# A change to a kernel

A Trainium2 kernel in Tile for eight cores. Each change is traced through the code before it is run; then its result is given, and at the end why.

## The inputs

From the reference program:

~~~python
kernel_name = 'mk_adj_preln_d4_adj_64_1af81e'
~~~

The reference program's inputs, by name, type and shape, before any split over the cores:

~~~text
x: bfloat16 [4096, 64]
adj: bfloat16 [4096, 4096]
L0_gnn_r: bfloat16 [1]
L0_gnn_w_att: bfloat16 [128, 1]
L0_gnn_b_att: bfloat16 [1]
L1_gnn_W: bfloat16 [128, 64]
L1_gnn_b: bfloat16 [64]
L2_gnn_W: bfloat16 [2, 128, 64]
L3_gnn_weight: bfloat16 [64, 64]
L3_gnn_bias: bfloat16 [64]
~~~

## The kernel

This version passes the check below.

~~~python
import contextlib
import concourse.bass as bass
from concourse import mybir
from concourse.masks import make_identity
F32 = mybir.dt.float32
BF = mybir.dt.bfloat16
I16 = mybir.dt.int16
ALU = mybir.AluOpType
AF = mybir.ActivationFunctionType
AX = mybir.AxisListType.X
GROUPS = [list(range(8))]
K = 84
BIG = 1.0e9
TMAX = 0.9999998807907104
ATMAX2 = 16.635532333438686
YMIN = 1.0e-7
FLOOR = 5.0e-8
PSC = 2.0 ** -20
def input_shard_spec():
    rows = (("core_a", "core_b", "hbm"), None)
    return {"adj": rows, "x": rows}
def kernel(tc, ins, outs):
    nc = tc.nc
    x, adj = ins["x"], ins["adj"]
    out = outs[0]
    V, A, G, PE = nc.vector, nc.scalar, nc.gpsimd, nc.tensor
    def load_table(set_id):
        A.add_instruction(mybir.InstLoadActFuncSet(
            name=nc.get_next_instruction_name(), engine=mybir.EngineType.Activation,
            ins=[], outs=[], act_func_set_id=set_id))
    with tc.sbuf_pool(name="cst", bufs=1) as cst, tc.sbuf_pool(name="wrk", bufs=2) as wrk, \
            contextlib.ExitStack() as es, \
            tc.manual_schedule(engines={mybir.EngineType.Activation, mybir.EngineType.PE}):
        stp = es.enter_context(tc.sbuf_pool(name="stp", bufs=1))
        def ct(shape, dt, name):
            return cst.tile(shape, dt, name=name)
        def bc(ap, n=4, d=64):
            return ap.unsqueeze(2).broadcast_to([128, n, d])
        xo = ct([128, 4, 64], BF, "xo")
        nc.sync.dma_start(out=xo[:], in_=x.rearrange("(s p) d -> p s d", p=128))
        rb = ct([128, 1], BF, "rb")
        nc.scalar.dma_start(out=rb[:], in_=ins["L0_gnn_r"][:].partition_broadcast(128))
        wat = ct([128, 128], BF, "wat")
        nc.scalar.dma_start(out=wat[:], in_=ins["L0_gnn_w_att"][:, 0].partition_broadcast(128))
        bb = ct([128, 1], BF, "bb")
        nc.sync.dma_start(out=bb[:], in_=ins["L0_gnn_b_att"][:].partition_broadcast(128))
        load_table(6)
        idn = ct([128, 128], BF, "idn")
        make_identity(nc, idn[:])
        epsv = ct([128, 1], F32, "epsv")
        V.memset(epsv[:], 1e-5)
        lnb = ct([128, 1], F32, "lnb")
        V.memset(lnb[:], 1.0e-25)
        def s4(name):
            return ct([128, 4], F32, name)
        def s1(name):
            return ct([128, 1], F32, name)
        rf = s1("rf")
        V.tensor_copy(out=rf[:], in_=rb[:])
        bf = s1("bf")
        V.tensor_copy(out=bf[:], in_=bb[:])
        c = s1("c")
        V.tensor_tensor(out=c[:], in0=rf[:], in1=rf[:], op=ALU.mult)
        V.reciprocal(out=c[:], in_=c[:])
        nc_ = s1("nc_")
        V.tensor_scalar(out=nc_[:], in0=c[:], scalar1=-1.0, scalar2=None, op0=ALU.mult)
        c2 = s1("c2")
        V.tensor_scalar(out=c2[:], in0=c[:], scalar1=2.0, scalar2=None, op0=ALU.mult)
        rabs = s1("rabs")
        V.scalar_tensor_tensor(out=rabs[:], in0=rf[:], scalar=-1.0, in1=rf[:], op0=ALU.mult, op1=ALU.max)
        sc = s1("sc")
        V.reciprocal(out=sc[:], in_=rabs[:])
        lsc = s1("lsc")
        A.activation(out=lsc[:], in_=sc[:], func=AF.Ln)
        nlsc = s1("nlsc")
        V.tensor_scalar(out=nlsc[:], in0=lsc[:], scalar1=-1.0, scalar2=None, op0=ALU.mult)
        lmx = s1("lmx")
        V.tensor_scalar(out=lmx[:], in0=rabs[:], scalar1=1.0 - 0.004, scalar2=None, op0=ALU.mult)
        A.activation(out=lmx[:], in_=lmx[:], func=AF.Ln)
        JT = ct([128, 8, 512], BF, "JT")
        V.memset(JT[:], 0.0)
        IT = ct([128, 4, 512], BF, "IT")
        V.memset(IT[:], 0.0)
        jn = stp.tile([128, 4, K], BF, name="jn")
        G.memset(jn[:], 0.0)
        G.memset(jn[:, :, 76:79], 1.0)
        gn32 = ct([128, 4, 34], F32, "gn")
        G.memset(gn32[:], 0.0)
        gn = gn32[:].bitcast(BF)
        IN = stp.tile([128, 4, 4, K], BF, name="IN")
        G.memset(IN[:], 0.0)
        G.memset(IN[:, 3, :, 81:84], 1.0)
        sm = s4("sm")
        V.tensor_reduce(out=sm[:], in_=xo[:], axis=AX, op=ALU.add)
        V.tensor_scalar(out=sm[:], in0=sm[:], scalar1=-1.0 / 64, scalar2=None, op0=ALU.mult)
        xc = stp.tile([128, 4, 64], F32, name="xc")
        V.tensor_tensor(out=xc[:], in0=xo[:], in1=bc(sm[:]), op=ALU.add)
        sq = stp.tile([128, 4, 64], F32, name="sq")
        V.tensor_tensor(out=sq[:], in0=xc[:], in1=xc[:], op=ALU.mult)
        s2 = s4("s2")
        V.tensor_reduce(out=s2[:], in_=sq[:], axis=AX, op=ALU.add)
        A.activation(out=s2[:], in_=s2[:], func=AF.Ln, scale=1.0 / 64, bias=epsv[:])
        rstd = s4("rstd")
        A.activation(out=rstd[:], in_=s2[:], func=AF.Exp, scale=-0.5)
        h = gn[:, :, 0:64]
        V.scalar_tensor_tensor(out=h, in0=xc[:], scalar=0.0, in1=bc(rstd[:]), op0=ALU.max, op1=ALU.mult)
        V.tensor_tensor(out=sq[:], in0=h, in1=h, op=ALU.mult)
        ybb = ct([128, 4, 3], F32, "ybb")
        y2 = ybb[:, :, 0]
        V.tensor_reduce(out=ybb[:, :, 0:1], in_=sq[:], axis=AX, op=ALU.add)
        G.tensor_copy(out=jn[:, :, 0:64], in_=h)
        ly = s4("ly")
        V.tensor_scalar(out=ly[:], in0=y2, scalar1=1e-15, scalar2=None, op0=ALU.max)
        A.activation(out=ly[:], in_=ly[:], func=AF.Ln)
        nn = s4("nn")
        A.activation(out=nn[:], in_=ly[:], func=AF.Exp, scale=0.5)
        tau = s4("tau")
        A.activation(out=tau[:], in_=ly[:], func=AF.Exp, scale=-0.5)
        bj = s4("bj")
        V.tensor_scalar(out=bj[:], in0=y2, scalar1=nc_[:], scalar2=1.0, op0=ALU.mult, op1=ALU.add)
        sgn = ct([128, 4, 2], F32, "sgn")
        pos, neg = sgn[:, :, 0], sgn[:, :, 1]
        V.tensor_scalar(out=pos, in0=bj[:], scalar1=0.0, scalar2=None, op0=ALU.is_ge)
        V.tensor_scalar(out=neg, in0=bj[:], scalar1=0.0, scalar2=None, op0=ALU.is_lt)
        babs = s4("babs")
        V.scalar_tensor_tensor(out=babs[:], in0=bj[:], scalar=-1.0, in1=bj[:], op0=ALU.mult, op1=ALU.max)
        V.tensor_scalar(out=babs[:], in0=babs[:], scalar1=FLOOR, scalar2=None, op0=ALU.max)
        V.tensor_scalar(out=nn[:], in0=nn[:], scalar1=sc[:], scalar2=TMAX, op0=ALU.mult, op1=ALU.min)
        lp = s4("lp")
        A.activation(out=lp[:], in_=nn[:], func=AF.Ln, bias=1.0)
        lm = s4("lm")
        A.activation(out=lm[:], in_=nn[:], func=AF.Ln, scale=-1.0, bias=1.0)
        load_table(2)
        rbabs = gn32[:, :, 33]
        V.reciprocal(out=rbabs, in_=babs[:])
        g1 = s4("g1")
        V.tensor_scalar(out=g1[:], in0=y2, scalar1=c[:], scalar2=1.0, op0=ALU.mult, op1=ALU.add)
        V.tensor_copy(out=gn[:, :, 64], in_=g1[:])
        V.tensor_tensor(out=gn[:, :, 65], in0=g1[:], in1=gn[:, :, 64], op=ALU.subtract)
        pr = stp.tile([128, 2, 4, 64], BF, name="pr")
        lr = ct([128, 2, 4], F32, "lr")
        for a in range(2):
            V.tensor_tensor(out=pr[:, a], in0=h, in1=wat[:, 64 * a:64 * a + 64].unsqueeze(1).broadcast_to([128, 4, 64]), op=ALU.mult)
        V.tensor_reduce(out=lr[:], in_=pr[:], axis=AX, op=ALU.add)
        V.tensor_tensor(out=ybb[:, :, 1:3], in0=sgn[:], in1=bc(babs[:], 4, 2), op=ALU.mult)
        def split3(E, src, dst, cols, n, tag):
            a, m, l = cols
            r = ct([128, 4, n], F32, "sp" + tag)
            E.tensor_copy(out=dst[:, :, a:a + n], in_=src)
            E.tensor_tensor(out=r[:], in0=src, in1=dst[:, :, a:a + n], op=ALU.subtract)
            E.tensor_copy(out=dst[:, :, m:m + n], in_=r[:])
            E.tensor_tensor(out=dst[:, :, l:l + n], in0=r[:], in1=dst[:, :, m:m + n], op=ALU.subtract)
        split3(V, ybb[:], jn, (64, 67, 70), 3, "y")
        V.tensor_copy(out=jn[:, :, 73:75], in_=jn[:, :, 64:65].broadcast_to([128, 4, 2]))
        V.tensor_copy(out=jn[:, :, 75:76], in_=jn[:, :, 67:68])
        V.tensor_copy(out=jn[:, :, 79:81], in_=sgn[:])
        V.tensor_tensor(out=lp[:], in0=lp[:], in1=lm[:], op=ALU.subtract)
        V.tensor_scalar(out=lp[:], in0=lp[:], scalar1=rabs[:], scalar2=0.5, op0=ALU.mult, op1=ALU.mult)
        V.tensor_tensor(out=tau[:], in0=tau[:], in1=lp[:], op=ALU.mult)
        V.tensor_tensor(out=lr[:], in0=lr[:], in1=tau[:].unsqueeze(1).broadcast_to([128, 2, 4]), op=ALU.mult)
        split3(V, lr[:, 1, :].unsqueeze(2), jn, (81, 82, 83), 1, "r")
        jt = stp.tile([K, 512], BF, name="jt")
        GN32 = ct([128, 8, 4, 34], F32, "GN")
        GN = GN32[:].bitcast(BF)
        adjT = ct([128, 32, 512], BF, "adjT")
        with tc.psum_pool(name="pst", bufs=1) as pst:
            pt = pst.tile([K, 4, 128], BF, name="pt")
            for s in range(4):
                PE.transpose(pt[:, s, :], jn[:, s, :], idn[:])
            V.tensor_copy(out=jt[:], in_=pt[:].rearrange("p a b -> p (a b)"))
            with tc.collective(replica_groups=GROUPS, shared_outs=[GN32[:], JT[0:K]], sems=2) as cc:
                rg, ra = cc.sems
                cc.remote_dma_broadcast_einops(GN32[:].rearrange("p r s f -> p r (s f)"), gn32[:].rearrange("p s f -> p (s f)"),
                                               remote_sem=rg, repeat="R p f -> S p R f")
                cc.remote_dma_broadcast_einops(JT[0:K], jt[:], remote_sem=ra, repeat="R p f -> S p R f")
                cc.wait_inc(rg, 16, acquire=[GN32[:]])
                cc.wait_inc(ra, 16, acquire=[JT[0:K]])
            G.tensor_tensor(out=jt[0:1, 0:8], in0=GN[0:1, :, 0, 0], in1=JT[0:1, :, 0], op=ALU.add)
            G.tensor_copy(out=gn[0:1, 0, 0:1], in_=jn[0:1, 0, 0:1])
            G.tensor_tensor(out=adjT[0:1, 0:32:4, 0], in0=jt[0:1, 0:8], in1=gn[0:1, 0, 0:1].broadcast_to([1, 8]), op=ALU.add)
            for q in range(8):
                nc.sync.dma_start_transpose(out=adjT[:, 4 * q:4 * q + 4, :], in_=adj[:, 512 * q:512 * q + 512])
            lown = s4("lown")
            V.tensor_scalar(out=lown[:], in0=lr[:, 0, :], scalar1=bf[:], scalar2=None, op0=ALU.add)
            split3(V, lown[:].unsqueeze(2), IN[:, 3, :, :], (76, 77, 78), 1, "l")
            kap = s4("kap")
            V.tensor_scalar(out=kap[:], in0=rbabs, scalar1=c[:], scalar2=None, op0=ALU.mult)
            km2 = s4("km2")
            V.tensor_scalar(out=km2[:], in0=kap[:], scalar1=-2.0, scalar2=None, op0=ALU.mult)
            hs = stp.tile([128, 4, 64], F32, name="hs")
            V.tensor_tensor(out=hs[:], in0=jn[:, :, 0:64], in1=bc(km2[:]), op=ALU.mult)
            V.tensor_copy(out=IN[:, 0, :, 0:64], in_=hs[:])
            V.tensor_tensor(out=IN[:, 1, :, 0:64], in0=hs[:], in1=IN[:, 0, :, 0:64], op=ALU.subtract)
            split3(V, kap[:].unsqueeze(2), IN[:, 0, :, :], (64, 73, 74), 1, "k")
            V.tensor_copy(out=IN[:, 0, :, 67:68], in_=IN[:, 0, :, 64:65])
            V.tensor_copy(out=IN[:, 0, :, 70:71], in_=IN[:, 0, :, 64:65])
            V.tensor_copy(out=IN[:, 0, :, 75:76], in_=IN[:, 0, :, 73:74])
            kx = s4("kx")
            V.tensor_tensor(out=kx[:], in0=kap[:], in1=y2, op=ALU.mult)
            split3(V, kx[:].unsqueeze(2), IN[:, 0, :, :], (76, 77, 78), 1, "x")
            V.tensor_scalar(out=IN[:, 0, :, 65:72:3], in0=neg.unsqueeze(2).broadcast_to([128, 4, 3]), scalar1=-1.0, scalar2=None, op0=ALU.mult)
            V.tensor_scalar(out=IN[:, 0, :, 66:73:3], in0=pos.unsqueeze(2).broadcast_to([128, 4, 3]), scalar1=-1.0, scalar2=None, op0=ALU.mult)
            V.tensor_scalar(out=IN[:, 2, :, 79], in0=neg, scalar1=BIG, scalar2=None, op0=ALU.mult)
            V.tensor_scalar(out=IN[:, 2, :, 80], in0=pos, scalar1=BIG, scalar2=None, op0=ALU.mult)
            for q in (3, 0, 1, 2):
                pi = pst.tile([K, 4, 128], BF, name="pi%d" % q)
                for s in range(4):
                    PE.transpose(pi[:, s, :], IN[:, q, s, :], idn[:])
                A.activation(out=IT[0:K, q, :], in_=pi[:].rearrange("p a b -> p (a b)"), func=AF.Copy)
        idn2 = ct([128, 128], BF, "idn2")
        G.tensor_scalar(out=idn2[:], in0=idn[:], scalar1=2.0, scalar2=None, op0=ALU.mult)
        onec = ct([128, 1], BF, "onec")
        G.memset(onec[:], 1.0)
        tri = ct([128, 128], BF, "tri")
        car = ct([128, 32], BF, "car")
        wbias = ct([128, 1], F32, "wbias")
        G.memset(wbias[:], 12800.0 - 32768.0)
        G.memset(tri[:], 0.0)
        G.affine_select(out=tri[:], in_=tri[:], compare_op=ALU.is_ge, fill=-128.0, base=0, pattern=[[1, 128]], channel_multiplier=-1)
        G.affine_select(out=tri[:], in_=tri[:], compare_op=ALU.not_equal, fill=32768.0, base=0, pattern=[[1, 128]], channel_multiplier=-1)
        G.memset(car[:], 0.0)
        G.affine_select(out=car[0:32, :], in_=car[0:32, :], compare_op=ALU.is_ge, fill=-128.0, base=0, pattern=[[1, 32]], channel_multiplier=-1)
        w1 = ct([64, 2, 64], BF, "w1")
        nc.scalar.dma_start(out=w1[:], in_=ins["L1_gnn_W"].rearrange("(a d) f -> d a f", a=2))
        w2 = ct([64, 2, 2, 64], BF, "w2")
        nc.scalar.dma_start(out=w2[:], in_=ins["L2_gnn_W"].rearrange("h (a d) f -> d h a f", a=2))
        w3 = ct([64, 64], BF, "w3")
        nc.scalar.dma_start(out=w3[:], in_=ins["L3_gnn_weight"][:, :])
        b1b = ct([128, 64], BF, "b1b")
        nc.scalar.dma_start(out=b1b[:], in_=ins["L1_gnn_b"][:].partition_broadcast(128))
        b3b = ct([128, 64], BF, "b3b")
        nc.scalar.dma_start(out=b3b[:], in_=ins["L3_gnn_bias"][:].partition_broadcast(128))
        es.close()
        lat = es.enter_context(tc.sbuf_pool(name="lat", bufs=1))
        bpool = lat
        B = lat.tile([128, 32, 512], BF, name="B")
        NQ = 16
        NN = 5
        MV = (4, 8, 12)
        SP = range(3, 15)
        WP = (6, 8, 10, 12)
        blk_es = contextlib.ExitStack()
        blk = blk_es.enter_context(tc.sbuf_pool(name="blk", bufs=3))
        blw = blk_es.enter_context(tc.sbuf_pool(name="blw", bufs=NQ))
        v = ct([128, 4, 66], F32, "v")
        with tc.manual_schedule(engines={mybir.EngineType.DVE, mybir.EngineType.Pool}), \
                tc.psum_pool(name="psv", bufs=1) as psv:
            va = psv.tile([128, 4, 128], F32, name="va")
            st = [dict() for _ in range(NQ)]
            def rs_of(q, u):
                t = 2 * q + u
                return t // 4, t % 4
            def jts(q, u):
                r, s = rs_of(q, u)
                return JT[:, r, 128 * s:128 * s + 128]
            def rbs(q, u):
                r, s = rs_of(q, u)
                return GN32[:, r, s, 33:34]
            def Bq(q):
                return B[:, 2 * q:2 * q + 2, :].rearrange("p a b -> p (a b)")
            def sigma_pe(q):
                px = psx_.tile([128, 2, 512], F32, name="px")
                for u in range(2):
                    PE.matmul(px[:, u, :], jts(q, u), IT[:, 3, :], start=True, stop=True)
                st[q]["px"] = px
            def sigma(q):
                A.activation(out=Bq(q), in_=st[q]["px"][:].rearrange("p a b -> p (a b)"), func=AF.Sigmoid)
            def mask(q, E):
                E.tensor_tensor(out=Bq(q), in0=Bq(q), in1=adjT[:, 2 * q:2 * q + 2, :].rearrange("p a b -> p (a b)"), op=ALU.mult)
            def dist_pe(q):
                st[q]["pu"] = []
                for u in range(2):
                    pu = psu.tile([128, 512], F32, name="pu")
                    PE.matmul(pu[:], jts(q, u), IT[:, 0, :], start=True, stop=False)
                    PE.matmul(pu[:], jts(q, u), IT[:, 1, :], start=False, stop=True)
                    st[q]["pu"].append(pu)
            def dist(q, act, mid=lambda: None):
                wb = blw.tile([128, 1024], BF, name="wb")
                D = blw.tile([128, 1024], BF, name="D")
                for u in range(2):
                    pu = st[q]["pu"][u]
                    sl = slice(512 * u, 512 * u + 512)
                    if u in act:
                        A.activation(out=wb[:, sl], in_=pu[:], func=AF.Abs, scale=rbs(q, u))
                    else:
                        V.tensor_scalar(out=wb[:, sl], in0=pu[:], scalar1=rbs(q, u), scalar2=0.0, op0=ALU.mult, op1=ALU.max)
                mid()
                V.tensor_scalar(out=D[:], in0=wb[:], scalar1=1.0, scalar2=PSC, op0=ALU.add, op1=ALU.mult)
                st[q].update(wb=wb, D=D)
            def dist2(q):
                V.tensor_tensor(out=st[q]["D"][:], in0=st[q]["D"][:], in1=st[q]["wb"][:], op=ALU.mult)
            def rootd(q):
                Y = blk.tile([128, 1024], BF, name="Y", bufs=5)
                A.activation(out=Y[:], in_=st[q]["D"][:], func=AF.Abs_reciprocal_sqrt, scale=PSC, bias=lnb[:])
                st[q]["Y"] = Y
            def prod(q):
                P = st[q]["D"]
                V.tensor_tensor(out=P[:], in0=P[:], in1=st[q]["Y"][:], op=ALU.mult)
            def times_b(q, E):
                E.tensor_tensor(out=Bq(q), in0=st[q]["Y"][:], in1=Bq(q), op=ALU.mult)
            def ysum(q, E):
                wb = st[q]["wb"]
                E.tensor_tensor(out=wb[:], in0=wb[:], in1=st[q]["D"][:], op=ALU.add)
                st[q]["ys"] = True
            def zsum(q):
                P = st[q]["D"]
                pz = psz.tile([128, 2, 512], F32, name="pz")
                wb = st[q]["wb"]
                parts = [wb] if "ys" in st[q] else [wb, P]
                for u in range(2):
                    for n, a in enumerate(parts):
                        PE.matmul(pz[:, u, :], idn2[:], a[:, 512 * u:512 * u + 512], start=(n == 0), stop=False)
                    PE.matmul(pz[:, u, :], jts(q, u), IT[:, 2, :], start=False, stop=True)
                st[q]["pz"] = pz
            def logz(q):
                Lg = blk.tile([128, 1024], BF, name="Lg", bufs=7)
                A.activation(out=Lg[:], in_=st[q]["pz"][:].rearrange("p a b -> p (a b)"), func=AF.Ln, bias=1.0)
                st[q]["Lg"] = Lg
            def clamp(q):
                Lg = st[q]["Lg"]
                for u in range(2):
                    sl = slice(512 * u, 512 * u + 512)
                    V.tensor_scalar(out=Lg[:, sl], in0=Lg[:, sl], scalar1=ATMAX2, scalar2=rbs(q, u), op0=ALU.min, op1=ALU.mult)
            def weigh(q, E):
                E.tensor_tensor(out=st[q]["Lg"][:], in0=st[q]["Lg"][:], in1=Bq(q), op=ALU.mult)
            def agg(q):
                W = st[q]["Lg"]
                for u in range(2):
                    t = 2 * q + u
                    for s in range(4):
                        PE.matmul(va[:, s, 0:66], W[:, 512 * u + 128 * s:512 * u + 128 * s + 128], GN[:, t // 4, t % 4, 0:66],
                                  start=(t == 0 and s == 0), stop=(t == 31), skip_group_check=True)
            def nonzero(q):
                V.tensor_scalar(out=Bq(q), in0=adjT[:, 2 * q:2 * q + 2, :].rearrange("p a b -> p (a b)"), scalar1=0.0, scalar2=None, op0=ALU.not_equal)
            with tc.psum_pool(name="psu", bufs=3) as psu, tc.psum_pool(name="psx_", bufs=2) as psx_:
                dist_pe(0)
                sigma_pe(0)
                sigma_pe(1)
                for q in range(NQ):
                    sigma(q)
                    dist(q, (0, 1) if q % 4 == 1 else (0,), (lambda: dist2(q - 1)) if q else (lambda: None))
                    if q + 1 < NQ:
                        dist_pe(q + 1)
                    if q + 2 < NQ:
                        sigma_pe(q + 2)
                    if q - 1 in MV:
                        mask(q - 1, V)
                    if q not in MV:
                        mask(q, G)
                dist2(NQ - 1)
                if NQ - 1 in MV:
                    mask(NQ - 1, V)
            load_table(15)
            with tc.psum_pool(name="psz", bufs=3) as psz:
                for q in range(NQ):
                    rootd(q)
                    prod(q)
                    if q < 3:
                        zsum(q)
                    times_b(q, V)
                    if q in SP:
                        ysum(q, G)
                load_table(6)
                for k in range(NQ + 5):
                    if k < NQ:
                        logz(k)
                    if 0 <= k - 1 < NQ:
                        clamp(k - 1)
                        weigh(k - 1, G if k - 1 in WP else V)
                    if 0 <= k - 4 < NN:
                        nonzero(k - 4)
                    if k + 3 < NQ:
                        zsum(k + 3)
                    if 0 <= k - 4 < NQ:
                        agg(k - 4)
            V.tensor_scalar(out=v[:], in0=va[:, :, 0:66], scalar1=PSC, scalar2=None, op0=ALU.mult)
        blk_es.close()
        late = es.enter_context(tc.sbuf_pool(name="late", bufs=1))
        Wt = B
        pa = es.enter_context(tc.psum_pool(name="pa", bufs=1))
        psx = es.enter_context(tc.psum_pool(name="psx", bufs=3))
        cT = ct([128, 512], BF, "cT")
        G.memset(cT[:], 0.0)
        cnt = ct([128, 4, 32], BF, "cnt")
        def counts():
            for q in range(NN, NQ):
                nonzero(q)
            vc = psx.tile([128, 4, 32], F32, name="pw")
            for t in range(32):
                for s in range(4):
                    PE.matmul(vc[:, s, t:t + 1], B[:, t, 128 * s:128 * s + 128], onec[:], start=(t == 0 and s == 0), stop=(t == 31), skip_group_check=True)
            V.tensor_copy(out=cnt[:], in_=vc[:])
            pc = psx.tile([32, 4, 128], BF, name="pw")
            for s in range(4):
                PE.transpose(pc[:, s, :], cnt[:, s, :], idn[:])
            A.activation(out=cT[0:32, :], in_=pc[:].rearrange("p a b -> p (a b)"), func=AF.Copy)
        wnext = [0]
        def weights(n):
            for t in range(wnext[0], min(32, wnext[0] + n)):
                pw = psx.tile([128, 512], F32, name="pw")
                PE.matmul(pw[:], tri[:], Wt[:, t, :], start=True, stop=False)
                PE.matmul(pw[:], car[:, t:t + 1].broadcast_to([128, 128]), cT[:], start=False, stop=True)
                A.activation(out=Wt[:, t, :].bitcast(I16), in_=pw[:], func=AF.Relu, bias=wbias[:])
            wnext[0] = min(32, wnext[0] + n)
        def big(name, dt=F32):
            return wrk.tile([128, 4, 64], dt, name=name)
        def w4(name):
            return wrk.tile([128, 4], F32, name=name)
        def rowsum(dst, a, b):
            t = big("rs")
            V.tensor_tensor(out=t[:], in0=a, in1=b, op=ALU.mult)
            V.tensor_reduce(out=dst, in_=t[:], axis=AX, op=ALU.add)
        def powr(dst, src, e, scale=1.0, bias=0.0):
            t = w4("lnt")
            A.activation(out=t[:], in_=src, func=AF.Ln, scale=scale, bias=bias)
            A.activation(out=dst, in_=t[:], func=AF.Exp, scale=e)
        acl = s4("acl")
        V.tensor_scalar(out=acl[:], in0=bj[:], scalar1=1e-15, scalar2=None, op0=ALU.max)
        racl = s4("racl")
        V.reciprocal(out=racl[:], in_=acl[:])
        gi = s4("gi")
        V.scalar_tensor_tensor(out=gi[:], in0=acl[:], scalar=0.5, in1=rbabs, op0=ALU.mult, op1=ALU.mult)
        cB = s4("cB")
        V.tensor_tensor(out=cB[:], in0=bj[:], in1=gi[:], op=ALU.mult)
        cx2 = s4("cx2")
        V.tensor_scalar(out=cx2[:], in0=y2, scalar1=c[:], scalar2=None, op0=ALU.mult)
        sox = s4("sox")
        V.tensor_reduce(out=sox[:], in_=xo[:], axis=AX, op=ALU.add)
        hv = w4("hv")
        rowsum(hv[:], h, v[:, :, 0:64])
        sv = w4("sv")
        V.tensor_tensor(out=sv[:], in0=v[:, :, 64], in1=v[:, :, 65], op=ALU.add)
        t1 = big("t1")
        G.tensor_tensor(out=t1[:], in0=v[:, :, 0:64], in1=bc(cB[:]), op=ALU.mult)
        cA = w4("cA")
        V.scalar_tensor_tensor(out=cA[:], in0=hv[:], scalar=c2[:], in1=sv[:], op0=ALU.mult, op1=ALU.subtract)
        V.tensor_tensor(out=cA[:], in0=cA[:], in1=gi[:], op=ALU.mult)
        sup = big("sup")
        V.tensor_tensor(out=sup[:], in0=h, in1=bc(cA[:]), op=ALU.mult)
        V.tensor_tensor(out=sup[:], in0=sup[:], in1=t1[:], op=ALU.add)
        un2 = w4("un2")
        rowsum(un2[:], sup[:], sup[:])
        lu = w4("lu")
        V.tensor_scalar(out=lu[:], in0=un2[:], scalar1=1e-15, scalar2=None, op0=ALU.max)
        A.activation(out=lu[:], in_=lu[:], func=AF.Ln)
        un = w4("un")
        A.activation(out=un[:], in_=lu[:], func=AF.Exp, scale=0.5, bias=lsc[:])
        uinv = w4("uinv")
        A.activation(out=uinv[:], in_=lu[:], func=AF.Exp, scale=-0.5, bias=nlsc[:])
        hsu = w4("hsu")
        rowsum(hsu[:], h, sup[:])
        th = w4("th")
        V.tensor_tensor(out=th[:], in0=un[:], in1=racl[:], op=ALU.mult)
        V.tensor_scalar(out=th[:], in0=th[:], scalar1=40.0, scalar2=None, op0=ALU.min)
        A.activation(out=th[:], in_=th[:], func=AF.Exp, scale=2.0)
        V.tensor_scalar(out=un[:], in0=th[:], scalar1=1.0, scalar2=None, op0=ALU.add)
        V.reciprocal(out=un[:], in_=un[:])
        V.scalar_tensor_tensor(out=th[:], in0=th[:], scalar=-1.0, in1=un[:], op0=ALU.add, op1=ALU.mult)
        sf = w4("sf")
        V.tensor_tensor(out=sf[:], in0=th[:], in1=uinv[:], op=ALU.mult)
        n1 = w4("n1")
        V.scalar_tensor_tensor(out=n1[:], in0=hsu[:], scalar=c2[:], in1=sf[:], op0=ALU.mult, op1=ALU.mult)
        ys = w4("ys")
        V.tensor_tensor(out=ys[:], in0=un2[:], in1=sf[:], op=ALU.mult)
        V.scalar_tensor_tensor(out=ys[:], in0=ys[:], scalar=c[:], in1=sf[:], op0=ALU.mult, op1=ALU.mult)
        V.tensor_scalar(out=n1[:], in0=n1[:], scalar1=1.0, scalar2=None, op0=ALU.add)
        dn = w4("dn")
        V.tensor_tensor(out=dn[:], in0=cx2[:], in1=ys[:], op=ALU.mult)
        V.tensor_tensor(out=dn[:], in0=dn[:], in1=n1[:], op=ALU.add)
        V.tensor_scalar(out=dn[:], in0=dn[:], scalar1=1e-15, scalar2=None, op0=ALU.max)
        V.reciprocal(out=dn[:], in_=dn[:])
        V.tensor_tensor(out=n1[:], in0=n1[:], in1=ys[:], op=ALU.add)
        V.tensor_tensor(out=n1[:], in0=n1[:], in1=dn[:], op=ALU.mult)
        n2 = w4("n2")
        V.tensor_tensor(out=n2[:], in0=bj[:], in1=sf[:], op=ALU.mult)
        V.tensor_tensor(out=n2[:], in0=n2[:], in1=dn[:], op=ALU.mult)
        o0 = big("o0")
        t2 = big("t2")
        V.tensor_tensor(out=o0[:], in0=h, in1=bc(n1[:]), op=ALU.mult)
        V.tensor_tensor(out=t2[:], in0=sup[:], in1=bc(n2[:]), op=ALU.mult)
        V.tensor_tensor(out=o0[:], in0=o0[:], in1=t2[:], op=ALU.add)
        on = w4("on")
        rowsum(on[:], o0[:], o0[:])
        V.tensor_scalar(out=on[:], in0=on[:], scalar1=1e-15, scalar2=None, op0=ALU.max)
        A.activation(out=on[:], in_=on[:], func=AF.Ln)
        A.activation(out=on[:], in_=on[:], func=AF.Exp, scale=-0.5, bias=lmx[:])
        so = w4("so")
        V.tensor_reduce(out=so[:], in_=o0[:], axis=AX, op=ALU.add)
        V.tensor_scalar(out=on[:], in0=on[:], scalar1=1.0, scalar2=None, op0=ALU.min)
        xr = ct([128, 4, 64], F32, "xr")
        V.tensor_tensor(out=o0[:], in0=o0[:], in1=bc(on[:]), op=ALU.mult)
        V.tensor_tensor(out=xr[:], in0=o0[:], in1=xo[:], op=ALU.add)
        V.tensor_tensor(out=so[:], in0=so[:], in1=on[:], op=ALU.mult)
        V.tensor_tensor(out=so[:], in0=so[:], in1=sox[:], op=ALU.add)
        ev = [[late.tile([128, 8, 2, 66 if i == 0 else 64], BF, name="ev%d%d" % (i, k)) for k in range(2)] for i in range(2)]
        evf = late.tile([128, 8, 2, 2, 64], BF, name="evf")
        if True:
            def stats(src, total=None):
                m = w4("lnm")
                if total is None:
                    V.tensor_reduce(out=m[:], in_=src, axis=AX, op=ALU.add)
                V.tensor_scalar(out=m[:], in0=m[:] if total is None else total, scalar1=-1.0 / 64, scalar2=None, op0=ALU.mult)
                xcb = big("xcb", BF)
                V.tensor_tensor(out=xcb[:], in0=src, in1=bc(m[:]), op=ALU.add)
                va_ = w4("lnv")
                rowsum(va_[:], xcb[:], xcb[:])
                rs = w4("lnr")
                powr(rs[:], va_[:], -0.5, scale=1.0 / 64, bias=epsv[:])
                return xcb, rs
            def transposed(hb, relu):
                ph = pa.tile([64, 4, 128], BF, name="ph")
                for s in range(4):
                    PE.transpose(ph[:, s, :], hb[:, s, :], idn[:])
                hT = wrk.tile([64, 4, 128], BF, name="hT")
                if relu:
                    V.tensor_scalar(out=hT[:], in0=ph[:], scalar1=0.0, scalar2=None, op0=ALU.max)
                else:
                    V.tensor_copy(out=hT[:], in_=ph[:])
                return hT
            def project(hT, w, n):
                py = pa.tile([128, 4, n], F32, name="py", padded_shape=[128, 4, 128])
                for s in range(4):
                    PE.matmul(py[:, s, :], hT[:, s, :], w, start=True, stop=True, skip_group_check=True)
                return py
            def evac(dst, src, rs):
                if rs is None:
                    V.tensor_copy(out=dst, in_=src)
                else:
                    V.tensor_tensor(out=dst, in0=src, in1=bc(rs[:]), op=ALU.mult)
            def gather(bufs, mine, n):
                with tc.collective(replica_groups=GROUPS, shared_outs=[bufs[0][:], bufs[1][:]], sems=2) as cc:
                    for k in range(2):
                        cc.remote_dma_broadcast_einops(bufs[k][:].rearrange("p r s f -> p r (s f)"),
                                                       mine[:, 2 * k:2 * k + 2, :].rearrange("p s f -> p (s f)"),
                                                       remote_sem=cc.sems[k], repeat="R p f -> S p R f")
                    for k in range(2):
                        cc.wait_inc(cc.sems[k], 16, acquire=[bufs[k][:]])
            def aggregate(bufs, adjm, own, n):
                pz = pa.tile([128, 4, n], F32, name="pz", padded_shape=[128, 4, 128])
                first = True
                if own is not None:
                    for s in range(4):
                        PE.matmul(pz[:, s, :], idn[:], own[:, s, :], start=first, stop=False, skip_group_check=True)
                        first = False
                for k in range(2):
                    for r in range(8):
                        for a in range(2):
                            t = 4 * r + 2 * k + a
                            for s in range(4):
                                PE.matmul(pz[:, s, :], adjm[:, t, 128 * s:128 * s + 128], bufs[k][:, r, a, :],
                                          start=first, stop=(k == 1 and r == 7 and a == 1), skip_group_check=True)
                                first = False
                return pz
            xcb, rs = stats(xr[:], so[:])
            hT = transposed(xcb, True)
            py = project(hT, w1[:].rearrange("d a f -> d (a f)"), 128)
            mine = wrk.tile([128, 4, 66], BF, name="mine1")
            G.memset(mine[:, :, 64:66], 1.0)
            evac(mine[:, :, 0:64], py[:, :, 64:128], rs)
            gather(ev[0], mine, 66)
            counts()
            weights(4)
            c1 = big("c1")
            V.tensor_tensor(out=c1[:], in0=py[:, :, 0:64], in1=bc(rs[:]), op=ALU.mult)
            V.tensor_tensor(out=c1[:], in0=c1[:], in1=b1b[:].unsqueeze(1).broadcast_to([128, 4, 64]), op=ALU.add)
            pz = aggregate(ev[0], adjT, mine, 66)
            weights(8)
            deg = w4("deg")
            V.tensor_scalar(out=deg[:], in0=pz[:, :, 64], scalar1=1.0, scalar2=None, op0=ALU.max)
            V.reciprocal(out=deg[:], in_=deg[:])
            z = big("z")
            V.tensor_tensor(out=z[:], in0=pz[:, :, 0:64], in1=bc(deg[:]), op=ALU.mult)
            V.tensor_tensor(out=z[:], in0=z[:], in1=c1[:], op=ALU.add)
            V.tensor_scalar(out=z[:], in0=z[:], scalar1=0.0, scalar2=None, op0=ALU.max)
            zn = w4("zn")
            rowsum(zn[:], z[:], z[:])
            V.tensor_scalar(out=zn[:], in0=zn[:], scalar1=1e-24, scalar2=None, op0=ALU.max)
            powr(zn[:], zn[:], -0.5)
            V.tensor_tensor(out=z[:], in0=z[:], in1=bc(zn[:]), op=ALU.mult)
            V.tensor_tensor(out=xr[:], in0=xr[:], in1=z[:], op=ALU.add)
            xcb, rs = stats(xr[:])
            load_table(0)
            hT = transposed(xcb, True)
            for hop in range(2):
                py = project(hT, w2[:, hop, :, :].rearrange("d a f -> d (a f)"), 128)
                mine = big("mine", BF)
                evac(mine[:], py[:, :, 0:64], rs if hop == 0 else None)
                gather(ev[1], mine, 64)
                weights(4)
                own = big("own", BF)
                evac(own[:], py[:, :, 64:128], rs if hop == 0 else None)
                pz = aggregate(ev[1], adjT, own, 64)
                if hop == 0:
                    hb = big("hb", BF)
                    A.activation(out=hb[:], in_=pz[:], func=AF.Tanh)
                    hT = transposed(hb, False)
                else:
                    A.activation(out=z[:], in_=pz[:], func=AF.Tanh)
                    load_table(6)
            V.tensor_tensor(out=xr[:], in0=xr[:], in1=z[:], op=ALU.add)
            weights(4)
            xcb, rs = stats(xr[:])
            hT = transposed(xcb, True)
            py = project(hT, w3[:, :], 64)
            mine = big("mine", BF)
            evac(mine[:], py[:], rs)
            gather(ev[1], mine, 64)
            V.tensor_tensor(out=xr[:], in0=xr[:], in1=b3b[:].unsqueeze(1).broadcast_to([128, 4, 64]), op=ALU.add)
            weights(32)
            pz = aggregate(ev[1], Wt, None, 64)
            fin = wrk.tile([128, 4, 64], BF, name="fin")
            V.scalar_tensor_tensor(out=fin[:], in0=pz[:], scalar=float(2 ** 27), in1=xr[:], op0=ALU.mult, op1=ALU.add)
            with tc.collective(replica_groups=GROUPS, shared_outs=[evf[:]], sems=1) as cc:
                (recv,) = cc.sems
                cc.remote_dma_broadcast_einops(evf[:].rearrange("p r a s f -> p r (a s f)"), fin[:].rearrange("p a b -> p (a b)"),
                                               remote_sem=recv, repeat="R p f -> S p R f")
                cc.wait_inc(recv, 16, acquire=[evf[:]])
            nc.sync.dma_start(out=out[:, :].rearrange("(r s p) d -> p r s d", s=4, p=128),
                              in_=evf[:].rearrange("p r a s d -> p r (a s) d"))
~~~

## The check

Each version is built for the chip and then run in the instruction-level simulator with its race detector on. The run must end, and the outputs must be finite and agree with the reference within bounds. A version can fail by a data race, a semaphore race, a deadlock, NaN or inf, wrong values, a read of memory that it has not written, or a refusal by the build. The simulator fills memory that was never written with NaN and refuses most reads of bytes that still belong to an earlier tile. Tile gives a tile its slot at its first write; tiles of one tag take their slots in the order in which the code first writes them, while other ready work may be reordered; a deadlock over slots is found when the kernel is built. The race detector takes semaphore waits and drains, with what follows from them, as order. Queue order serves between TensorE's matmuls and transposes, except in the row-tile case below; on another engine it does not order a compute instruction's write after an earlier compute instruction's read, whatever the distance. It also counts as data races, when nothing orders them, two engines on one PSUM bank and 32-partition quadrant, reads included; two matmuls from different row tiles of one tiling mode into one bank and quadrant; and two Pool instructions in which different Q7 cores both read or both write the same 16 partitions, the cores being counted from each operand's start partition. A wait on an engine's compute instruction covers its earlier compute instructions. Most reads of SBUF or PSUM bytes last written under another tensor's name are refused, padding included.

## Change 1, to the kernel above

~~~diff
--- before.py
+++ after.py
@@ -230,6 +230,23 @@
         nc.scalar.dma_start(out=b1b[:], in_=ins["L1_gnn_b"][:].partition_broadcast(128))
         b3b = ct([128, 64], BF, "b3b")
         nc.scalar.dma_start(out=b3b[:], in_=ins["L3_gnn_bias"][:].partition_broadcast(128))
+        acl = s4("acl")
+        V.tensor_scalar(out=acl[:], in0=bj[:], scalar1=1e-15, scalar2=None, op0=ALU.max)
+        racl = s4("racl")
+        V.reciprocal(out=racl[:], in_=acl[:])
+        gi = s4("gi")
+        V.scalar_tensor_tensor(out=gi[:], in0=acl[:], scalar=0.5, in1=rbabs, op0=ALU.mult, op1=ALU.mult)
+        cB = s4("cB")
+        V.tensor_tensor(out=cB[:], in0=bj[:], in1=gi[:], op=ALU.mult)
+        cBB = s4("cBB")
+        V.tensor_tensor(out=cBB[:], in0=cB[:], in1=cB[:], op=ALU.mult)
+        cx2 = s4("cx2")
+        V.tensor_scalar(out=cx2[:], in0=y2, scalar1=c[:], scalar2=None, op0=ALU.mult)
+        sox = s4("sox")
+        V.tensor_scalar(out=sox[:], in0=sm[:], scalar1=1.0, scalar2=None, op0=ALU.mult)
+        shm = s4("shm")
+        V.tensor_reduce(out=shm[:], in_=h, axis=AX, op=ALU.add)
+        V.tensor_scalar(out=shm[:], in0=shm[:], scalar1=-1.0 / 64, scalar2=None, op0=ALU.mult)
         es.close()
         lat = es.enter_context(tc.sbuf_pool(name="lat", bufs=1))
         bpool = lat
@@ -381,11 +398,7 @@
         psx = es.enter_context(tc.psum_pool(name="psx", bufs=3))
         cT = ct([128, 512], BF, "cT")
         G.memset(cT[:], 0.0)
-        cnt = ct([128, 4, 32], BF, "cnt")
         def counts():
-            for q in range(NN, NQ):
-                nonzero(q)
-            vc = psx.tile([128, 4, 32], F32, name="pw")
             for t in range(32):
                 for s in range(4):
                     PE.matmul(vc[:, s, t:t + 1], B[:, t, 128 * s:128 * s + 128], onec[:], start=(t == 0 and s == 0), stop=(t == 31), skip_group_check=True)
@@ -402,6 +415,8 @@
                 PE.matmul(pw[:], car[:, t:t + 1].broadcast_to([128, 128]), cT[:], start=False, stop=True)
                 A.activation(out=Wt[:, t, :].bitcast(I16), in_=pw[:], func=AF.Relu, bias=wbias[:])
             wnext[0] = min(32, wnext[0] + n)
+        cnt = ct([128, 4, 32], BF, "cnt")
+        vc = pa.tile([128, 4, 32], F32, name="vc")
         def big(name, dt=F32):
             return wrk.tile([128, 4, 64], dt, name=name)
         def w4(name):
@@ -414,84 +429,99 @@
             t = w4("lnt")
             A.activation(out=t[:], in_=src, func=AF.Ln, scale=scale, bias=bias)
             A.activation(out=dst, in_=t[:], func=AF.Exp, scale=e)
-        acl = s4("acl")
-        V.tensor_scalar(out=acl[:], in0=bj[:], scalar1=1e-15, scalar2=None, op0=ALU.max)
-        racl = s4("racl")
-        V.reciprocal(out=racl[:], in_=acl[:])
-        gi = s4("gi")
-        V.scalar_tensor_tensor(out=gi[:], in0=acl[:], scalar=0.5, in1=rbabs, op0=ALU.mult, op1=ALU.mult)
-        cB = s4("cB")
-        V.tensor_tensor(out=cB[:], in0=bj[:], in1=gi[:], op=ALU.mult)
-        cx2 = s4("cx2")
-        V.tensor_scalar(out=cx2[:], in0=y2, scalar1=c[:], scalar2=None, op0=ALU.mult)
-        sox = s4("sox")
-        V.tensor_reduce(out=sox[:], in_=xo[:], axis=AX, op=ALU.add)
-        hv = w4("hv")
-        rowsum(hv[:], h, v[:, :, 0:64])
-        sv = w4("sv")
-        V.tensor_tensor(out=sv[:], in0=v[:, :, 64], in1=v[:, :, 65], op=ALU.add)
-        t1 = big("t1")
-        G.tensor_tensor(out=t1[:], in0=v[:, :, 0:64], in1=bc(cB[:]), op=ALU.mult)
-        cA = w4("cA")
-        V.scalar_tensor_tensor(out=cA[:], in0=hv[:], scalar=c2[:], in1=sv[:], op0=ALU.mult, op1=ALU.subtract)
-        V.tensor_tensor(out=cA[:], in0=cA[:], in1=gi[:], op=ALU.mult)
-        sup = big("sup")
-        V.tensor_tensor(out=sup[:], in0=h, in1=bc(cA[:]), op=ALU.mult)
-        V.tensor_tensor(out=sup[:], in0=sup[:], in1=t1[:], op=ALU.add)
-        un2 = w4("un2")
-        rowsum(un2[:], sup[:], sup[:])
-        lu = w4("lu")
-        V.tensor_scalar(out=lu[:], in0=un2[:], scalar1=1e-15, scalar2=None, op0=ALU.max)
-        A.activation(out=lu[:], in_=lu[:], func=AF.Ln)
-        un = w4("un")
-        A.activation(out=un[:], in_=lu[:], func=AF.Exp, scale=0.5, bias=lsc[:])
-        uinv = w4("uinv")
-        A.activation(out=uinv[:], in_=lu[:], func=AF.Exp, scale=-0.5, bias=nlsc[:])
-        hsu = w4("hsu")
-        rowsum(hsu[:], h, sup[:])
-        th = w4("th")
-        V.tensor_tensor(out=th[:], in0=un[:], in1=racl[:], op=ALU.mult)
-        V.tensor_scalar(out=th[:], in0=th[:], scalar1=40.0, scalar2=None, op0=ALU.min)
-        A.activation(out=th[:], in_=th[:], func=AF.Exp, scale=2.0)
-        V.tensor_scalar(out=un[:], in0=th[:], scalar1=1.0, scalar2=None, op0=ALU.add)
-        V.reciprocal(out=un[:], in_=un[:])
-        V.scalar_tensor_tensor(out=th[:], in0=th[:], scalar=-1.0, in1=un[:], op0=ALU.add, op1=ALU.mult)
-        sf = w4("sf")
-        V.tensor_tensor(out=sf[:], in0=th[:], in1=uinv[:], op=ALU.mult)
-        n1 = w4("n1")
-        V.scalar_tensor_tensor(out=n1[:], in0=hsu[:], scalar=c2[:], in1=sf[:], op0=ALU.mult, op1=ALU.mult)
-        ys = w4("ys")
-        V.tensor_tensor(out=ys[:], in0=un2[:], in1=sf[:], op=ALU.mult)
-        V.scalar_tensor_tensor(out=ys[:], in0=ys[:], scalar=c[:], in1=sf[:], op0=ALU.mult, op1=ALU.mult)
-        V.tensor_scalar(out=n1[:], in0=n1[:], scalar1=1.0, scalar2=None, op0=ALU.add)
-        dn = w4("dn")
-        V.tensor_tensor(out=dn[:], in0=cx2[:], in1=ys[:], op=ALU.mult)
-        V.tensor_tensor(out=dn[:], in0=dn[:], in1=n1[:], op=ALU.add)
-        V.tensor_scalar(out=dn[:], in0=dn[:], scalar1=1e-15, scalar2=None, op0=ALU.max)
-        V.reciprocal(out=dn[:], in_=dn[:])
-        V.tensor_tensor(out=n1[:], in0=n1[:], in1=ys[:], op=ALU.add)
-        V.tensor_tensor(out=n1[:], in0=n1[:], in1=dn[:], op=ALU.mult)
-        n2 = w4("n2")
-        V.tensor_tensor(out=n2[:], in0=bj[:], in1=sf[:], op=ALU.mult)
-        V.tensor_tensor(out=n2[:], in0=n2[:], in1=dn[:], op=ALU.mult)
-        o0 = big("o0")
-        t2 = big("t2")
-        V.tensor_tensor(out=o0[:], in0=h, in1=bc(n1[:]), op=ALU.mult)
-        V.tensor_tensor(out=t2[:], in0=sup[:], in1=bc(n2[:]), op=ALU.mult)
-        V.tensor_tensor(out=o0[:], in0=o0[:], in1=t2[:], op=ALU.add)
-        on = w4("on")
-        rowsum(on[:], o0[:], o0[:])
-        V.tensor_scalar(out=on[:], in0=on[:], scalar1=1e-15, scalar2=None, op0=ALU.max)
-        A.activation(out=on[:], in_=on[:], func=AF.Ln)
-        A.activation(out=on[:], in_=on[:], func=AF.Exp, scale=-0.5, bias=lmx[:])
-        so = w4("so")
-        V.tensor_reduce(out=so[:], in_=o0[:], axis=AX, op=ALU.add)
-        V.tensor_scalar(out=on[:], in0=on[:], scalar1=1.0, scalar2=None, op0=ALU.min)
         xr = ct([128, 4, 64], F32, "xr")
-        V.tensor_tensor(out=o0[:], in0=o0[:], in1=bc(on[:]), op=ALU.mult)
-        V.tensor_tensor(out=xr[:], in0=o0[:], in1=xo[:], op=ALU.add)
-        V.tensor_tensor(out=so[:], in0=so[:], in1=on[:], op=ALU.mult)
-        V.tensor_tensor(out=so[:], in0=so[:], in1=sox[:], op=ALU.add)
+        xcb0 = ct([128, 4, 64], BF, "xcb0")
+        rs0 = w4("rs0")
+        with tc.manual_schedule(engines={mybir.EngineType.DVE, mybir.EngineType.Pool}):
+            names = "sv e cA p r_ hsu q_ un2 lu un uinv th d rd hc u2 ta n2a a1 ys d1 nn dn kk N m1 m2 al be so on".split()
+            S = {n: s4("x_" + n)[:] for n in names}
+            def tt(o, a, b, op=ALU.mult, E=V):
+                E.tensor_tensor(out=o, in0=a, in1=b, op=op)
+            def ts(o, a, k, op, k2=None, op2=None):
+                V.tensor_scalar(out=o, in0=a, scalar1=k, scalar2=k2, op0=op, **({} if op2 is None else dict(op1=op2)))
+            vv = v[:, :, 0:64]
+            sq2 = wrk.tile([128, 2, 4, 64], F32, name="sq2")
+            dots = wrk.tile([128, 2, 4], F32, name="dots")
+            vsum = w4("vsum")
+            hv, qv = dots[:, 0], dots[:, 1]
+            tt(sq2[:, 1], vv, vv, E=G)
+            tt(sq2[:, 0], h, vv)
+            tt(S["sv"], v[:, :, 64], v[:, :, 65], ALU.add)
+            V.tensor_reduce(out=dots[:, 0:1], in_=sq2[:, 0:1], axis=AX, op=ALU.add)
+            V.tensor_reduce(out=dots[:, 1:2], in_=sq2[:, 1:2], axis=AX, op=ALU.add)
+            V.scalar_tensor_tensor(out=S["e"], in0=hv, scalar=c2[:], in1=S["sv"], op0=ALU.mult, op1=ALU.subtract)
+            tt(S["r_"], cB[:], hv)
+            tt(S["cA"], S["e"], gi[:])
+            tt(S["q_"], cBB[:], qv)
+            tt(S["p"], S["cA"], y2)
+            V.tensor_reduce(out=vsum[:], in_=vv, axis=AX, op=ALU.add)
+            tt(S["hsu"], S["p"], S["r_"], ALU.add)
+            tt(S["un2"], S["hsu"], S["r_"], ALU.add)
+            tt(S["un2"], S["un2"], S["cA"])
+            tt(S["un2"], S["un2"], S["q_"], ALU.add)
+            ts(S["lu"], S["un2"], 1e-15, ALU.max)
+            A.activation(out=S["lu"], in_=S["lu"], func=AF.Ln)
+            A.activation(out=S["un"], in_=S["lu"], func=AF.Exp, scale=0.5, bias=lsc[:])
+            A.activation(out=S["uinv"], in_=S["lu"], func=AF.Exp, scale=-0.5, bias=nlsc[:])
+            ts(S["hc"], S["hsu"], c2[:], ALU.mult)
+            ts(S["u2"], S["un2"], c[:], ALU.mult)
+            nonzero(NN)
+            tt(S["th"], S["un"], racl[:])
+            ts(S["th"], S["th"], 40.0, ALU.min)
+            A.activation(out=S["th"], in_=S["th"], func=AF.Exp, scale=2.0)
+            nonzero(NN + 1)
+            ts(S["d"], S["th"], 1.0, ALU.add)
+            V.scalar_tensor_tensor(out=S["uinv"], in0=S["th"], scalar=-1.0, in1=S["uinv"], op0=ALU.add, op1=ALU.mult)
+            V.reciprocal(out=S["d"], in_=S["d"])
+            sf = S["un"]
+            tt(sf, S["uinv"], S["d"])
+            tt(S["ta"], S["u2"], sf)
+            tt(S["a1"], S["hc"], sf)
+            tt(S["n2a"], bj[:], sf)
+            tt(S["ys"], S["ta"], sf)
+            ts(S["a1"], S["a1"], 1.0, ALU.add)
+            tt(S["be"], S["n2a"], cB[:])
+            tt(S["d1"], cx2[:], S["ys"])
+            tt(S["nn"], S["a1"], S["ys"], ALU.add)
+            tt(S["kk"], S["n2a"], S["hsu"])
+            tt(S["dn"], S["d1"], S["a1"], ALU.add)
+            tt(S["m1"], S["nn"], y2)
+            tt(S["m2"], S["n2a"], S["un2"])
+            ts(S["dn"], S["dn"], 1e-15, ALU.max)
+            V.scalar_tensor_tensor(out=S["m1"], in0=S["kk"], scalar=2.0, in1=S["m1"], op0=ALU.mult, op1=ALU.add)
+            tt(S["m2"], S["m2"], S["n2a"])
+            V.reciprocal(out=S["rd"], in_=S["dn"])
+            tt(S["m1"], S["m1"], S["nn"])
+            tt(S["al"], S["n2a"], S["cA"])
+            tt(S["be"], S["be"], S["rd"])
+            tt(S["N"], S["m1"], S["m2"], ALU.add)
+            tt(S["al"], S["al"], S["nn"], ALU.add)
+            tt(S["N"], S["N"], S["rd"])
+            tt(S["al"], S["al"], S["rd"])
+            tt(S["N"], S["N"], S["rd"])
+            ts(S["on"], S["N"], 1e-15, ALU.max)
+            A.activation(out=S["on"], in_=S["on"], func=AF.Ln)
+            A.activation(out=S["on"], in_=S["on"], func=AF.Exp, scale=-0.5, bias=lmx[:])
+            tt(S["so"], S["al"], shm[:])
+            V.scalar_tensor_tensor(out=S["e"], in0=vsum[:], scalar=-1.0 / 64, in1=S["be"], op0=ALU.mult, op1=ALU.mult)
+            nonzero(NN + 2)
+            tt(S["so"], S["so"], S["e"], ALU.add)
+            V.scalar_tensor_tensor(out=S["be"], in0=S["on"], scalar=1.0, in1=S["be"], op0=ALU.min, op1=ALU.mult)
+            V.scalar_tensor_tensor(out=S["al"], in0=S["on"], scalar=1.0, in1=S["al"], op0=ALU.min, op1=ALU.mult)
+            V.scalar_tensor_tensor(out=S["so"], in0=S["on"], scalar=1.0, in1=S["so"], op0=ALU.min, op1=ALU.mult)
+            t1 = big("t1")
+            t2 = big("t2")
+            tt(t2[:], vv, bc(S["be"]), E=G)
+            tt(t1[:], h, bc(S["al"]))
+            tt(S["so"], S["so"], sox[:], ALU.add)
+            tt(t1[:], t1[:], xo[:], ALU.add)
+            tt(xr[:], t1[:], t2[:], ALU.add)
+            tt(xcb0[:], xr[:], bc(S["so"]), ALU.add)
+            sq0 = big("sq0")
+            tt(sq0[:], xcb0[:], xcb0[:])
+            V.tensor_reduce(out=rs0[:], in_=sq0[:], axis=AX, op=ALU.add)
+            A.activation(out=rs0[:], in_=rs0[:], func=AF.Ln, scale=1.0 / 64, bias=epsv[:])
+            A.activation(out=rs0[:], in_=rs0[:], func=AF.Exp, scale=-0.5)
         ev = [[late.tile([128, 8, 2, 66 if i == 0 else 64], BF, name="ev%d%d" % (i, k)) for k in range(2)] for i in range(2)]
         evf = late.tile([128, 8, 2, 2, 64], BF, name="evf")
         if True:
@@ -551,19 +581,20 @@
                                           start=first, stop=(k == 1 and r == 7 and a == 1), skip_group_check=True)
                                 first = False
                 return pz
-            xcb, rs = stats(xr[:], so[:])
-            hT = transposed(xcb, True)
+            rs = rs0
+            hT = transposed(xcb0, True)
             py = project(hT, w1[:].rearrange("d a f -> d (a f)"), 128)
             mine = wrk.tile([128, 4, 66], BF, name="mine1")
             G.memset(mine[:, :, 64:66], 1.0)
             evac(mine[:, :, 0:64], py[:, :, 64:128], rs)
             gather(ev[0], mine, 66)
-            counts()
-            weights(4)
+            for q in range(NN + 3, NQ):
+                nonzero(q)
             c1 = big("c1")
             V.tensor_tensor(out=c1[:], in0=py[:, :, 0:64], in1=bc(rs[:]), op=ALU.mult)
             V.tensor_tensor(out=c1[:], in0=c1[:], in1=b1b[:].unsqueeze(1).broadcast_to([128, 4, 64]), op=ALU.add)
             pz = aggregate(ev[0], adjT, mine, 66)
+            counts()
             weights(8)
             deg = w4("deg")
             V.tensor_scalar(out=deg[:], in0=pz[:, :, 64], scalar1=1.0, scalar2=None, op0=ALU.max)
@@ -576,6 +607,7 @@
             rowsum(zn[:], z[:], z[:])
             V.tensor_scalar(out=zn[:], in0=zn[:], scalar1=1e-24, scalar2=None, op0=ALU.max)
             powr(zn[:], zn[:], -0.5)
+            weights(3)
             V.tensor_tensor(out=z[:], in0=z[:], in1=bc(zn[:]), op=ALU.mult)
             V.tensor_tensor(out=xr[:], in0=xr[:], in1=z[:], op=ALU.add)
             xcb, rs = stats(xr[:])
~~~

### Trace

1. Hunks in order.
 - Before `es.close()`: `acl`, `racl`, `gi`, `cB`, `cx2` move up; `cBB`, `shm` are new; `sox` is now a copy of `sm`.
 - `counts()`: loses its `nonzero` loop and its `vc` from tag `pw`. `vc` becomes its own tag in `pa`; `cnt` moves down.
 - The middle block: vector forms `sup`, `o0` are replaced by [128,4] scalars in 31 `x_*` tiles, plus `sq2`, `dots`, `vsum`, `xcb0`, `rs0`, `sq0`. DVE and Pool go in written order, with `nonzero(5..7)` in between.
 - Layer 1: uses `xcb0`, `rs0`; `nonzero(8..15)` follows the gather; `counts()` follows the aggregate; `weights` is 8, then 3 after `powr`.

2. PSUM: `pa` holds `ph`, `py`, `pz` and now `vc` (4*32*4 = 512 bytes, padded to one bank), so 4 banks. `psx` holds 3 slots of `pw`. The total is 7 of 8, since `psv` and its `va` are closed. Space holds.

3. SBUF at its peak, while `blk` and `blw` are open.
 - `cst`: the large tiles are `adjT` 32768, `GN32` 4352, `JT` 8192, `IT` 4096, with the rest near 7100, about 56512. About 76 small tiles at 32 bytes plus three at 64 give 2624. Sum 59136.
 - `B` 32768, `blw` 2*16*2048 = 65536, `blk` (5+7)*2048 = 24576. Running sum 182016.
 - `wrk`: six fp32 `big` tags 12288, `sq2` 4096, four BF tags 4096, `mine1` 1088, `hT` 2048, `fin` 1024, nine small tags 576. Sum 25216.
 - Total 207232 against about 208 KiB. It fits with about 5,600 spare; `stp` is gone by then.

4. Is `B` overwritten by `nonzero` too soon? The last reader of the old `Bq(q)` is `weigh(q)`, long traced. Tile's tracking orders the new write after it. The first reader of the not-equal values is `counts()`, after `nonzero` 0..4 in the main loop, 5, 6, 7 in the block and 8..15 after the gather. All 16 indices are present. `weights` reads `Wt = B` and `cT` after `counts()`. `aggregate(ev[0], adjT, ...)` reads `adjT`, not `B`. Chunks: 8, 3, 4, 4, 4, then 32 capped, so all 32 are covered before `aggregate(ev[1], Wt, ...)`.

5. `vc` first written by the matmul with `start=(t == 0 and s == 0)`: that clears the bank's written-bits, and later columns overwrite at t's own column. Each column is written once. `pz` is in another bank, so its group is not disturbed.

6. Signs of the mean. `sm` was multiplied by -1/64 in the prologue and its later use leaves it so; `sox = sm` is the negative mean of `xo`. `shm` is the negative mean of `h`. `so = al*shm - vsum*be/64` is the negative mean of o0, formed before `be` and `al` are scaled. After scaling by min(on, 1) and adding `sox`, `xcb0 = xr + so` is centred. This matches the old `stats`.

7. Algebra of the dots. With sup = cA*h + cB*v: h·sup = cA*y2 + cB*hv = `p + r_`, and |sup|² = cA*(p + 2 r_) + cBB*qv, as `un2` computes. `al = (n2a*cA + nn)*rd`, `be = n2a*cB*rd`: equal to the old n1 and n2*sup combination. `N` = (nn²*y2 + 2 nn*n2a*hsu + n2a²*un2)*rd²: correct. Exact arithmetic gives the old result.

8. Is the range of the intermediates also kept? Old:
 `scalar_tensor_tensor(out=th, in0=th, scalar=-1.0, in1=un, op0=add, op1=mult)` with `un` = 1/(th+1), so th became a tanh, at most 1, and then `sf = th*uinv`. New:
 `V.scalar_tensor_tensor(out=S["uinv"], in0=S["th"], scalar=-1.0, in1=S["uinv"], ...)`, which forms (e-1)*uinv before `tt(sf, S["uinv"], S["d"])` divides. The argument is capped at 40 and the exponential has `scale=2.0`, so e reaches exp(80) = 5.5e34. fp32 ends at 3.4e38, so `uinv` above about 6100 overflows when the cap is reached.

9. Does the cap meet a large `uinv`? `uinv` = rabs/sqrt(max(un2, 1e-15)), since `nlsc` = ln(rabs). Take a row with `bj` = 1 - c*y2 below 0: `acl` = 1e-15, `racl` = 1e15, `gi` = 0.5e-15/|bj|, and `cB` = bj*gi is about -0.5e-15. `sup` is then of order 1e-15 times v, `un2` near 1e-30, and `lu` is clamped at 1e-15. `un` = 3.2e-8/rabs; un*racl = 3.2e7/rabs, so the cap 40 is reached for any ordinary radius. `uinv` = 3.2e7*rabs. With rabs = 1 the product is 5.5e34*3.2e7 = 1.8e42: inf. With rabs = 0.02 it is 3.5e40: still inf.

10. Do such rows occur? `h` is a layer-normalised row through ReLU, 64 wide, so `y2` is near 32. `bj` is negative whenever |r| is below about 5.6. The value of `L0_gnn_r` is not printed. The code carries `pos`/`neg` columns, a `BIG` penalty for mixed signs, the `TMAX` clip of sqrt(y2)/|r| and the 1e-15 floor on `acl`, all of which concern rows at or beyond the ball. A radius near 1 makes nearly every row such a row.

11. What follows an inf: `sf = inf * 1.8e-35` = inf, since `d` is finite and its reciprocal is a normal fp32. `n2a = bj*inf` = -inf; `ta = u2*inf` = inf; `ys` = inf; `dn` = inf, or NaN from mixed signs; `rd` = 0; `al = (...)*rd` is inf times 0 = NaN. `min` on `on` does not clean `al`. `xr` takes NaN, and through `xcb0` and the gather so does the output. No line after step 8 restores a bound.

12. Remaining places. Two-source Pool ops `tt(sq2[:, 1], vv, vv, E=G)` and `tt(t2, vv, ...)` use SBUF only, on full 128 partitions, and each Q7 core keeps its own 16 partitions. ACT work between DVE steps (`lu`, `th`, `on`) has true data dependencies that Tile turns into semaphores. All activations there are Ln and Exp after `load_table(6)`; the next switch is `load_table(0)`, before the Tanh hops. No unwritten name is read: every `S[...]` is written before its first read.

13. Weighing. Order, space and algebra close; the reassociated product of step 8 does not. It needs rows with negative `bj`, which the ReLU'd norm near 5.7 makes likely and the printed guards point to. The forecast is that inf arises in `S["uinv"]` and becomes NaN in `xr`. The doubt is only the unprinted radius.

Verdict before the run: it produces NaN or inf (chance of passing: 21 in 100).

### Result

The version produced NaN or inf.

~~~text
concourse.bass_interp.WorkerFailure: Worker process crashed during simulation: 1 (exit code 1), 2 (exit code 1), 3 (exit code 1), 4 (exit code 1), 5 (exit code 1), 6 (exit code 1), 7 (exit code 1), 8 (exit code 1)
Worker 1 raised bass_rust.NonfiniteError: x_uinv_1072 has 512 nonfinite elements, 100%
(The other workers' errors are in this exception's `raised`, and on stderr.)
~~~

## Trying a fix

Step 8 found it: all 512 elements (128 by 4) of `x_uinv_1072` are nonfinite on worker 1, from the product written to `S["uinv"]`. A repair must multiply by the reciprocal in `S["d"]` first, so that the factor meeting `uinv` is at most 1.

~~~diff
--- before.py
+++ after.py
@@ -472,8 +472,8 @@
             nonzero(NN + 1)
             ts(S["d"], S["th"], 1.0, ALU.add)
-            V.scalar_tensor_tensor(out=S["uinv"], in0=S["th"], scalar=-1.0, in1=S["uinv"], op0=ALU.add, op1=ALU.mult)
             V.reciprocal(out=S["d"], in_=S["d"])
+            V.scalar_tensor_tensor(out=S["th"], in0=S["th"], scalar=-1.0, in1=S["d"], op0=ALU.add, op1=ALU.mult)
             sf = S["un"]
-            tt(sf, S["uinv"], S["d"])
+            tt(sf, S["th"], S["uinv"])
             tt(S["ta"], S["u2"], sf)
             tt(S["a1"], S["hc"], sf)
~~~

With the argument capped at 40, `th` peaks near 5.5e34 and its reciprocal near 1.8e-35 stays normal, so the quotient is at most 1 and `sf` is bounded by `uinv`, as in the original. Later squares of `n2a` meet `un2` near 1e-30 and stay finite. No tile or instruction is added. The remaining risk is a hidden fault: cancellation in `N`, or a race further on, which the early stop hid. Chance of passing: 85 in 100.

The patched version passed the check.

The pass confirms that dividing first removes the overflow, and it shows no second fault; the patched version was not run on a chip. This cures the fault with the change's scalars and block order kept. It gives up the independent product between `S["d"]` and its reciprocal. "A repair must multiply by the reciprocal in `S["d"]` first" is too strong: a smaller cap on the argument would also bound the product.

## Why change 1 failed

The rule is the range of fp32: a regrouped product must stay finite at each intermediate step, not only in its final value. The Trainium skill's VectorE page gives that engine's compute as fp32 internally; the sizes come from the code. Before the change, `(th - 1) * un` with `un` = 1/(th + 1) brought the exponential back to at most 1 before `uinv` met it.

On a chip the same product overflows too, and the nonfinite values reach `xr` and the output (not run). This is harm, not a checker's objection.

The trace in hindsight. Step 8 decided it, by asking whether the regrouped product keeps its range; step 9 supplied the size of `uinv`, and both hold. Step 11 gives `rd` only as 0, which holds where `dn` is inf but not where it is NaN.

Step 10 rested on a radius that is not printed. The 100% in the message settles that the overflow is general in the reporting worker, as rows with negative `bj` would give; that these rows are the reason is likely. Step 11's path to NaN was not run, because the check stopped at `x_uinv_1072`. The findings that space, `vc`, means and algebra are clean are borne out in the simulator by the patched version, which keeps those lines and passes; the exact space total is not shown by a pass.

To carry over. When a change regroups a product or quotient, recompute the largest intermediate, using any cap after its scale and any floors on the other factors, against the fp32 limit; equal algebra does not keep equal range.
